# Coupled-oscillator Runge-Kutta scan with FP4 gated feed-forward, normalisation and residual

A Trainium2 kernel in raw Bass, and a series of changes to it. Each change is traced through the code, then its result is given.

A setup block unpacks FP4 weights on the Vector engine, has the Scalar engine write their fp16 high parts and the Vector engine their low parts to `wffn`, and splits the scaled coupling matrix into `wscan`. Sixteen time blocks of sixteen steps then run four Runge-Kutta stages per step: the Scalar engine takes tanh, the Tensor engine multiplies by `wscan` into `scan_ps`, Pool adds the linear terms, and the Vector engine reduces the sum into the next state. While block `k` scans, the feed-forward of block `k - 1` is threaded through its 64 stages by `PE_AT`, with products in `gu_ps` and `y_ps`, followed by an RMS normalisation and a residual add. Named semaphores order the hand-overs between engines inside a block, and `end_of_block` clears those listed in `names` and then runs an all-engine barrier. A final block runs the feed-forward of the last scan block on its own.

## The inputs

The reference program's inputs, by name, type and shape:

~~~text
x: float32 [8, 256, 512]
cond_2048: float32 [8, 512]
L0_cond_coupling: float32 [512, 512]
L0_cond_bias: float32 [512]
L0_ffn_gate_up_packed: int32 [2816, 64]
L0_ffn_gate_up_scales: float16 [4, 2816]
L0_ffn_down_packed: int32 [512, 176]
L0_ffn_down_scales: float16 [11, 512]
~~~

## The kernel

This version passes the check below.

~~~python
from contextlib import ExitStack
import numpy as np
import concourse.bass as bass
from concourse import mybir
F32 = mybir.dt.float32
F16 = mybir.dt.float16
I32 = mybir.dt.int32
ALU = mybir.AluOpType
ACT = mybir.ActivationFunctionType
AX = mybir.AxisListType
B, T, N = 8, 256, 512
I = 1408
P = 128
KT = N // P
CB = KT * B
STEPS = 16
BLOCKS = T // STEPS
STAGES = 4 * STEPS
TOK = STEPS * B
UNITS = I // P
UW = 2 * KT * P + N
DT, EPSILON, ALPHA, BETA, CLAMP = 0.01, 0.08, 0.7, 0.8, 20.0
S = 65536.0
CH = DT / 2
AH = CH * EPSILON
COEF = [CH, 2 * CH, CH / 3]
STAGE_COEF = [0, 0, 1, 2]
def linear_parts():
    r, p, q1, q2, q3, q4, one = np.eye(7)
    a, b = AH, BETA
    p2 = p + a * (q1 + ALPHA * one - b * p)
    p3 = p + a * (q2 + ALPHA * one - b * p2)
    p4 = p + 2 * a * (q3 + ALPHA * one - b * p3)
    p_next = (-p + p2 + 2 * p3 + p4 + a * (q4 + ALPHA * one - b * p4)) / 3
    return np.stack([q1 + CH * (r - p), q1 + CH * (r - p2), q1 + 2 * CH * (r - p3),
                     (-q1 + q2 + 2 * q3 + q4 + CH * (r - p4)) / 3, p_next])
LINEAR = linear_parts()
ROWS = len(LINEAR)
BY_R, BY_P, BY_Q1, BY_Q2, BY_Q3, BY_Q4, BY_ONE = range(7)
CUBE = [-COEF[STAGE_COEF[i]] / (3 * S * S) for i in range(4)]
SHIFT = [(COEF[STAGE_COEF[i]] + LINEAR[i, BY_Q1 + i]) / CUBE[i] for i in range(4)]
W_SCALE = 64.0
H_SCALE = 2.0 ** -9
Y_SCALE = W_SCALE * H_SCALE
FP4_BITS = 2.0 ** 14
EPS = 1e-6
FFN_FIRST, FFN_LAST = 4, 54
GU_PARTS = 3
DOWN_PARTS = 3
def ffn_schedule():
    order = []
    for u in range(UNITS + 1):
        if u < UNITS:
            order += [("gate_up", u, j, 1.0) for j in range(2 * GU_PARTS * KT)]
        if u >= 1:
            order += [("down", u - 1, j, N / 2 / P) for j in range(2 * DOWN_PARTS)]
    total = sum(c for *_, c in order)
    at, done, spent = [[] for _ in range(STAGES)], {}, 0.0
    for kind, u, j, cost in order:
        s = FFN_FIRST + int(spent / total * (FFN_LAST + 1 - FFN_FIRST))
        if kind == "gate_up" and j == 2 * GU_PARTS * KT - 1:
            done[u] = s
        if kind == "down":
            s = max(s, done[u] + 5)
        at[s].append((kind, u, j))
        spent += cost
    return at, done
PE_AT, GATE_UP_AT = ffn_schedule()
LAST_DOWN = max(s for s in range(STAGES) if PE_AT[s])
def program(nc, x, drive, cond_t, coupling_t, bias_t, packed, scales, out):
    ctx = ExitStack()
    def sb(name, shape, dt=F32):
        return ctx.enter_context(nc.sbuf_tensor(name, shape, dt))
    def sem(name):
        return ctx.enter_context(nc.semaphore(name))
    with ctx:
        coup = sb("coup", [P, KT, N])
        wscan = sb("wscan", [P, 3, 2, KT, N], F16)
        hist = sb("hist", [P, KT, STEPS, B])
        q_raw = sb("q_raw", [P, KT, B])
        q_stage = [sb(f"q_stage{i}", [P, KT, B]) for i in (2, 3, 4)]
        p_state = sb("p_state", [P, KT, B])
        p_sum = sb("p_sum", [P, KT, B])
        th = sb("th", [P, KT, 2, B], F16)
        t32 = sb("t32", [P, KT, B])
        q_sq = sb("q_sq", [P, KT, B])
        q_cub = sb("q_cub", [P, KT, B])
        by = {n: sb(f"by_{n}", [P, ROWS, KT, B]) for n in ("drive", "p", "q1", "q2", "q3", "one")}
        term = sb("term", [P, ROWS, KT, B])
        sum_r = sb("sum_r", [P, ROWS, KT, B])
        sum_p = sb("sum_p", [P, ROWS, KT, B])
        sum_q1 = sb("sum_q1", [P, ROWS, KT, B])
        sum_q2 = sb("sum_q2", [P, ROWS, KT, B])
        sum_q3 = sb("sum_q3", [P, ROWS, KT, B])
        bias = sb("bias", [P, KT])
        bias_s = sb("bias_s", [P, KT, B])
        dr = sb("dr", [P, STEPS, KT, B])
        wffn = sb("wffn", [P, UNITS, 2, UW], F16)
        raw = [sb(f"raw{i}", [P, UW], I32) for i in range(2)]
        sc = [sb(f"sc{i}", [P, UW], F16) for i in range(2)]
        nib = sb("nib", [P, UW], I32)
        nib2 = sb("nib2", [P, UW], I32)
        w32 = sb("w32", [P, UW])
        shift = sb("shift", [P, 1], I32)
        xh = sb("xh", [P, KT, TOK], F16)
        xl = sb("xl", [P, KT, TOK], F16)
        silu = [sb(f"silu{i}", [P, TOK]) for i in range(2)]
        h32 = [sb(f"h32_{i}", [P, TOK]) for i in range(2)]
        hh = [sb(f"hh{i}", [P, TOK], F16) for i in range(2)]
        hl = [sb(f"hl{i}", [P, TOK], F16) for i in range(2)]
        junk = sb("junk", [P, N])
        sumsq = sb("sumsq", [P, 1])
        meansq = sb("meansq", [P, 1])
        rinv = sb("rinv", [P, 1])
        mhalf = sb("mhalf", [P, 1])
        xres = sb("xres", [P, N])
        osb = sb("osb", [P, N])
        HALF = 256
        scan_ps = ctx.enter_context(nc.psum_tensor("scan_ps", [P, 4 * HALF], F32))
        gu_ps = [ctx.enter_context(nc.psum_tensor(f"gu_ps{i}", [P, 512], F32)) for i in range(2)]
        y_ps = ctx.enter_context(nc.psum_tensor("y_ps", [P, N], F32))
        prod = scan_ps[:, 0:2 * HALF].rearrange("p (h r) -> p h r", h=2)
        local_ps = scan_ps[:, 2 * HALF:2 * HALF + CB].rearrange("p (c b) -> p c b", b=B)
        three = scan_ps[:, 0:3 * HALF].rearrange("p (k r) -> p r k", k=3)[:, 0:CB, :]
        three = three.rearrange("p (c b) k -> p c b k", b=B)
        stored = sem("stored")
        loaded = sem("loaded")
        raw_in = [sem(f"raw_in{i}") for i in range(2)]
        scan_in = sem("scan_in")
        names = ["q_ready", "tanh_hi", "tanh_32", "tanh_lo", "products", "squared", "cubed", "local_in",
                 "clipped", "pool_local", "pool_link", "dve_link", "p_ready", "r_read", "drive_hi", "drive_lo",
                 "xh_ready", "xl_ready", "gu_ready", "silu_ready", "h32_ready", "hh_ready", "hl_ready", "down_done",
                 "y_ready", "sumsq_ready", "rinv_ready", "out_ready", "xres_in", "osb_free", "dequant",
                 "dq_nib", "dq_w32", "dq_hi", "dq_lo"]
        sems = {n: sem(n) for n in names}
        first_num = min(s.num for s in sems.values())
        last_num = max(s.num for s in sems.values())
        assert last_num - first_num == len(names) - 1
        q_ready, tanh_hi, tanh_32, tanh_lo = (sems[n] for n in names[0:4])
        products, squared, cubed, local_in = (sems[n] for n in names[4:8])
        clipped, pool_local, pool_link, dve_link, p_ready, r_read, drive_hi, drive_lo = (
            sems[n] for n in names[8:16])
        xh_ready, xl_ready, gu_ready, silu_ready, h32_ready, hh_ready, hl_ready, down_done = (
            sems[n] for n in names[16:24])
        y_ready, sumsq_ready, rinv_ready, out_ready, xres_in, osb_free = (sems[n] for n in names[24:30])
        dq_nib, dq_w32, dq_hi, dq_lo = (sems[n] for n in names[31:35])
        def end_of_block():
            nc.gpsimd.sem_clear(range(first_num, last_num + 1))
            nc.all_engine_barrier()
        def gate_up(pe, u, j):
            half, r = divmod(j, GU_PARTS * KT)
            kt, which = divmod(r, GU_PARTS)
            part, tokens = ((0, xh), (0, xl), (1, xh), (1, xl))[which]
            col = (half * KT + kt) * P
            if j == 0 and u >= 2:
                pe.wait_ge(h32_ready, u - 1)
            i = nc.tensor.matmul(gu_ps[u % 2][:, half * P:(half + 1) * P], wffn[:, u, part, col:col + P],
                                 tokens[:, kt, :], start=(r == 0), stop=(r == GU_PARTS * KT - 1))
            if j == 2 * GU_PARTS * KT - 1:
                i.then_inc(gu_ready, 1)
        def down(pe, u, j):
            if j == 0:
                pe.wait_ge(hl_ready, u + 1)
            which, half = divmod(j, 2)
            part, h = ((0, hh), (0, hl), (1, hh), (1, hl))[which]
            cols = slice(half * N // 2, (half + 1) * N // 2)
            i = nc.tensor.matmul(y_ps[:, cols], h[u % 2][:, :], wffn[:, u, part, 2 * KT * P:][:, cols],
                                 start=(u == 0 and j == 0), stop=(u == UNITS - 1 and which == DOWN_PARTS - 1),
                                 skip_group_check=True)
            if j == 2 * DOWN_PARTS - 1:
                i.then_inc(down_done, 1)
        def ffn_silu(act, u):
            act.wait_ge(gu_ready, u + 1)
            if u >= 2:
                act.wait_ge(h32_ready, u - 1)
            nc.scalar.activation(silu[u % 2][:, :], gu_ps[u % 2][:, 0:P], ACT.Silu,
                                 scale=1.0 / W_SCALE).then_inc(silu_ready, 1)
        def ffn_h32(dve, u):
            dve.wait_ge(silu_ready, u + 1)
            if u >= 2:
                dve.wait_ge(hl_ready, u - 1)
            nc.vector.scalar_tensor_tensor(h32[u % 2][:, :], gu_ps[u % 2][:, P:2 * P], H_SCALE / W_SCALE,
                                           silu[u % 2][:, :], ALU.mult, ALU.mult).then_inc(h32_ready, 1)
        def ffn_hh(act, u):
            act.wait_ge(h32_ready, u + 1)
            if u >= 2:
                act.wait_ge(down_done, u - 1)
            nc.scalar.activation(hh[u % 2][:, :], h32[u % 2][:, :], ACT.Copy).then_inc(hh_ready, 1)
        def ffn_hl(dve, u):
            dve.wait_ge(hh_ready, u + 1)
            nc.vector.tensor_tensor(hl[u % 2][:, :], h32[u % 2][:, :], hh[u % 2][:, :],
                                    ALU.subtract).then_inc(hl_ready, 1)
        def hist_high(act, c):
            nc.scalar.activation(xh[:, c, :], hist[:, c].rearrange("p t b -> p (t b)"), ACT.Copy,
                                 scale=1.0 / S).then_inc(xh_ready, 1)
        def hist_low(dve, c):
            dve.wait_ge(xh_ready, c + 1)
            nc.vector.scalar_tensor_tensor(xl[:, c, :], hist[:, c].rearrange("p t b -> p (t b)"), 1.0 / S,
                                           xh[:, c, :], ALU.mult, ALU.subtract).then_inc(xl_ready, 1)
        def norm_sum(act):
            act.wait_ge(down_done, UNITS)
            nc.scalar.activation(junk[:, :], y_ps[:, :], ACT.Square,
                                 accum_out=sumsq[:, 0:1]).then_inc(sumsq_ready, 1)
        def norm_root(pool):
            pool.wait_ge(sumsq_ready, 1)
            nc.gpsimd.tensor_scalar(meansq[:, :], sumsq[:, :], 1.0 / N, EPS * Y_SCALE * Y_SCALE,
                                    ALU.mult, ALU.add).then_inc(rinv_ready, 1)
            pool.wait_ge(rinv_ready, 1)
            nc.gpsimd.tensor_tensor(rinv[:, :], meansq[:, :], mhalf[:, :], ALU.pow).then_inc(rinv_ready, 1)
        def norm_out(dve, n):
            if n == 0:
                dve.wait_ge(rinv_ready, 2)
                dve.wait_ge(xres_in, 16)
                dve.wait_ge(osb_free, 1)
            c = slice(n * P, (n + 1) * P)
            nc.vector.scalar_tensor_tensor(osb[:, c], y_ps[:, c], rinv[:, 0:1], xres[:, c],
                                           ALU.mult, ALU.add).then_inc(out_ready, 1)
        def sp_residual(sp, k):
            sp.wait_ge(stored, 16)
            sp.sem_inc(stored, -16)
            sp.sem_inc(osb_free, 1)
            sp.dma_start(xres[:, :], x_rows(x, k)).then_inc(xres_in, 16)
        def sp_store(sp, k):
            sp.wait_ge(out_ready, KT)
            sp.dma_start(x_rows(out, k), osb[:, :]).then_inc(stored, 16)
        def x_rows(ap, k):
            return ap.rearrange("b (k t) n -> k t b n", t=STEPS)[k]
        with nc.Block() as block:
            @block.sync
            def _(sp):
                sp.dma_start(coup[:, :, :], coupling_t).then_inc(scan_in, 16)
                sp.dma_start(q_raw[:, :, :], cond_t).then_inc(scan_in, 16)
                sp.dma_start(bias[:, :], bias_t).then_inc(scan_in, 16)
                sp.dma_start(dr[:, 0:8, :, :], drive[0]).then_inc(loaded, 16)
                for u in range(UNITS):
                    if u >= 2:
                        sp.wait_ge(dq_lo, u - 1)
                    words = packed[u].unsqueeze(1)
                    sp.dma_start(raw[u % 2][:, :], words.to_broadcast([P // 8, 8, UW])).then_inc(raw_in[u % 2], 16)
                    sp.dma_start(sc[u % 2][:, :], scales[u:u + 1, :].to_broadcast([P, UW])).then_inc(raw_in[u % 2], 16)
                sp.wait_ge(loaded, 16)
            @block.gpsimd
            def _(pool):
                nc.gpsimd.iota(shift[:, :], [[0, 1]], base=0, channel_multiplier=1).then_inc(pool_link, 1)
                for name, column, scale in (("drive", BY_R, S), ("p", BY_P, 1.0), ("q1", BY_Q1, 1.0),
                                            ("q2", BY_Q2, 1.0), ("q3", BY_Q3, 1.0)):
                    for row in range(ROWS):
                        nc.gpsimd.memset(by[name][:, row], float(LINEAR[row, column] * scale))
                nc.gpsimd.memset(mhalf[:, :], -0.5)
            @block.scalar
            def _(act):
                nc.scalar.preload_act_table(ACT.Silu)
                act.wait_ge(scan_in, 48)
                for n, coef in enumerate(COEF):
                    nc.scalar.activation(wscan[:, n, 0], coup[:, :, :], ACT.Copy,
                                         scale=coef * S).then_inc(tanh_hi, 1)
                for u in range(UNITS):
                    act.wait_ge(dq_w32, u + 1)
                    nc.scalar.activation(wffn[:, u, 0, :], w32[:, :], ACT.Copy).then_inc(dq_hi, 1)
            @block.vector
            def _(dve):
                count = [0]
                def link(ins):
                    count[0] += 1
                    ins.then_inc(dve_link, 1)
                    dve.wait_ge(dve_link, count[0])
                dve.wait_ge(scan_in, 48)
                nc.vector.tensor_scalar(p_state[:, :, :], q_raw[:, :, :], S, None, ALU.mult)
                nc.vector.tensor_scalar(hist[:, :, STEPS - 1, :], q_raw[:, :, :], S, None, ALU.mult)
                nc.vector.tensor_scalar(bias_s[:, :, :], bias[:, :].unsqueeze(2).to_broadcast([P, KT, B]), S, None,
                                        ALU.mult)
                dve.wait_ge(pool_link, 1)
                link(nc.vector.tensor_scalar(shift[:, :], shift[:, :], 7, 2, ALU.bitwise_and,
                                             ALU.logical_shift_left))
                link(nc.vector.tensor_copy(q_raw[:, :, :], hist[:, :, STEPS - 1, :]))
                for row in range(ROWS):
                    nc.vector.tensor_scalar(by["one"][:, row], bias_s[:, :, :], float(LINEAR[row, BY_R]),
                                            float(LINEAR[row, BY_ONE] * S), ALU.mult, ALU.add)
                for n, coef in enumerate(COEF):
                    dve.wait_ge(tanh_hi, n + 1)
                    nc.vector.scalar_tensor_tensor(wscan[:, n, 1], coup[:, :, :], coef * S, wscan[:, n, 0],
                                                   ALU.mult, ALU.subtract)
                for u in range(UNITS):
                    dve.wait_ge(raw_in[u % 2], 32 * (u // 2 + 1))
                    link(nc.vector.tensor_scalar(nib[:, :], raw[u % 2][:, :], shift[:, 0:1], 15,
                                                 ALU.logical_shift_right, ALU.bitwise_and))
                    link(nc.vector.scalar_tensor_tensor(nib2[:, :], nib[:, :], 3, nib[:, :],
                                                        ALU.logical_shift_left, ALU.bitwise_or))
                    link(nc.vector.tensor_scalar(nib[:, :], nib2[:, :], 0x47, 9, ALU.bitwise_and,
                                                 ALU.logical_shift_left))
                    fp4 = nib[:, :].bitcast(F16).rearrange("p (n two) -> p n two", two=2)[:, :, 0]
                    nc.vector.scalar_tensor_tensor(w32[:, :], fp4, FP4_BITS * W_SCALE, sc[u % 2][:, :],
                                                   ALU.mult, ALU.mult).then_inc(dq_w32, 1)
                    dve.wait_ge(dq_hi, u + 1)
                    nc.vector.tensor_tensor(wffn[:, u, 1, :], w32[:, :], wffn[:, u, 0, :],
                                            ALU.subtract).then_inc(dq_lo, 1)
                    dve.wait_ge(dq_lo, u + 1)
        end_of_block()
        def time_block(k, ffn):
            with nc.Block() as block:
                @block.sync
                def _(sp):
                    sp.dma_start(dr[:, 8:16, :, :], drive[2 * k + 1]).then_inc(drive_hi, 16)
                    if ffn:
                        sp_residual(sp, k - 1)
                    sp.wait_ge(r_read, 8)
                    sp.dma_start(dr[:, 0:8, :, :], drive[2 * k + 2]).then_inc(drive_lo, 16)
                    sp.wait_ge(drive_lo, 16)
                    if ffn:
                        sp_store(sp, k - 1)
                @block.tensor
                def _(pe):
                    for s in range(STAGES):
                        w = STAGE_COEF[s % 4]
                        pe.wait_ge(tanh_hi, s + 1)
                        for c in range(KT):
                            for kt in range(KT):
                                nc.tensor.matmul(prod[:, 0, c * B:(c + 1) * B],
                                                 wscan[:, w, 1, kt, c * P:(c + 1) * P], th[:, kt, 0, :],
                                                 start=(c == 0 and kt == 0), stop=False, skip_group_check=True)
                        pe.wait_ge(tanh_lo, s + 1)
                        for c in range(KT):
                            for kt in range(KT):
                                last = nc.tensor.matmul(prod[:, :, c * B:(c + 1) * B],
                                                        wscan[:, w, 0, kt, c * P:(c + 1) * P], th[:, kt, :, :],
                                                        start=False, stop=(c == KT - 1 and kt == KT - 1),
                                                        skip_group_check=True)
                        last.then_inc(products, 1)
                        if ffn:
                            for n, (kind, u, j) in enumerate(PE_AT[s]):
                                if kind == "gate_up" and u == 0 and j == 0:
                                    pe.wait_ge(xl_ready, KT)
                                (gate_up if kind == "gate_up" else down)(pe, u, j)
                @block.scalar
                def _(act):
                    for s in range(STAGES):
                        q = q_raw if s % 4 == 0 else q_stage[s % 4 - 1]
                        if s:
                            act.wait_ge(q_ready, s)
                        nc.scalar.activation(th[:, :, 0, :], q[:, :, :], ACT.Tanh,
                                             scale=1.0 / S).then_inc(tanh_hi, 1)
                        nc.scalar.activation(t32[:, :, :], q[:, :, :], ACT.Tanh, scale=1.0 / S).then_inc(tanh_32, 1)
                        if ffn:
                            if s < KT:
                                hist_high(act, s)
                            for u in range(UNITS):
                                if s == GATE_UP_AT[u] + 1:
                                    ffn_silu(act, u)
                                if s == GATE_UP_AT[u] + 3:
                                    ffn_hh(act, u)
                            if s == LAST_DOWN + 1:
                                norm_sum(act)
                @block.vector
                def _(dve):
                    linear = [sum_p[:, 0], sum_q1[:, 1], sum_q2[:, 2], sum_q3[:, 3]]
                    for s in range(STAGES):
                        t, i = divmod(s, 4)
                        before = hist[:, :, (t - 1) % STEPS, :]
                        q = before if i == 0 else q_stage[i - 1][:, :, :]
                        q_next = q_raw if i == 3 else q_stage[i]
                        if i == 0 and t:
                            dve.wait_ge(clipped, t)
                        elif s:
                            dve.wait_ge(q_ready, s)
                        nc.vector.tensor_tensor(q_sq[:, :, :], q, q, ALU.mult).then_inc(squared, 1)
                        dve.wait_ge(squared, s + 1)
                        nc.vector.scalar_tensor_tensor(q_cub[:, :, :], q_sq[:, :, :], SHIFT[i], q,
                                                       ALU.add, ALU.mult).then_inc(cubed, 1)
                        dve.wait_ge(tanh_32, s + 1)
                        nc.vector.tensor_tensor(th[:, :, 1, :], t32[:, :, :], th[:, :, 0, :],
                                                ALU.subtract).then_inc(tanh_lo, 1)
                        dve.wait_ge(cubed, s + 1)
                        dve.wait_ge(pool_local, s + 1)
                        nc.vector.scalar_tensor_tensor(local_ps, q_cub[:, :, :], CUBE[i], linear[i],
                                                       ALU.mult, ALU.add).then_inc(local_in, 1)
                        if i == 3:
                            nc.vector.scalar_tensor_tensor(p_sum[:, :, :], q, float(LINEAR[4, BY_Q4]),
                                                           sum_q3[:, 4], ALU.mult, ALU.add).then_inc(dve_link, 1)
                            dve.wait_ge(dve_link, t + 1)
                            nc.vector.tensor_scalar(p_state[:, :, :], p_sum[:, :, :], -CLAMP * S, CLAMP * S,
                                                    ALU.max, ALU.min).then_inc(p_ready, 1)
                        if ffn:
                            if s < KT:
                                hist_low(dve, s)
                            for u in range(UNITS):
                                if s == GATE_UP_AT[u] + 2:
                                    ffn_h32(dve, u)
                                if s == GATE_UP_AT[u] + 4:
                                    ffn_hl(dve, u)
                            if LAST_DOWN + 3 <= s < LAST_DOWN + 3 + KT:
                                norm_out(dve, s - LAST_DOWN - 3)
                        dve.wait_ge(products, s + 1)
                        dve.wait_ge(local_in, s + 1)
                        nc.vector.tensor_reduce(q_next[:, :, :], three, AX.X, ALU.add).then_inc(q_ready, 1)
                        if i == 3:
                            dve.wait_ge(q_ready, s + 1)
                            if ffn and t == 0:
                                dve.wait_ge(xl_ready, KT)
                            nc.vector.tensor_scalar(hist[:, :, t, :], q_raw[:, :, :], -CLAMP * S, CLAMP * S,
                                                    ALU.max, ALU.min).then_inc(clipped, 1)
                @block.gpsimd
                def _(pool):
                    count = [0]
                    def link(ins):
                        count[0] += 1
                        ins.then_inc(pool_link, 1)
                        pool.wait_ge(pool_link, count[0])
                    def add_times(to, x, name, base, first, signal=link):
                        rows = slice(first, ROWS)
                        wide = x.unsqueeze(1).to_broadcast([P, ROWS - first, KT, B])
                        link(nc.gpsimd.tensor_tensor(term[:, rows], wide, by[name][:, rows], ALU.mult))
                        signal(nc.gpsimd.tensor_tensor(to[:, rows], term[:, rows], base[:, rows], ALU.add))
                    def to_dve(ins):
                        ins.then_inc(pool_local, 1)
                        locals_done[0] += 1
                        pool.wait_ge(pool_local, locals_done[0])
                    locals_done = [0]
                    for t in range(STEPS):
                        if t == 8:
                            pool.wait_ge(drive_hi, 16)
                        wide = dr[:, t].unsqueeze(1).to_broadcast([P, ROWS, KT, B])
                        nc.gpsimd.tensor_tensor(term[:, :], wide, by["drive"][:, :], ALU.mult).then_inc(r_read, 1)
                        pool.wait_ge(r_read, t + 1)
                        link(nc.gpsimd.tensor_tensor(sum_r[:, :], term[:, :], by["one"][:, :], ALU.add))
                        if t:
                            pool.wait_ge(p_ready, t)
                        add_times(sum_p, p_state[:, :, :], "p", sum_r, 0, to_dve)
                        if t:
                            pool.wait_ge(clipped, t)
                        add_times(sum_q1, hist[:, :, (t - 1) % STEPS, :], "q1", sum_p, 1, to_dve)
                        pool.wait_ge(q_ready, 4 * t + 1)
                        add_times(sum_q2, q_stage[0][:, :, :], "q2", sum_q1, 2, to_dve)
                        pool.wait_ge(q_ready, 4 * t + 2)
                        add_times(sum_q3, q_stage[1][:, :, :], "q3", sum_q2, 3, to_dve)
                        if ffn and t == (LAST_DOWN + 1) // 4:
                            norm_root(pool)
            end_of_block()
        time_block(0, ffn=False)
        with nc.Block() as block:
            @block.sync
            def _(sp):
                sp.sem_inc(stored, 16)
        with nc.Fori(1, BLOCKS) as k:
            time_block(k, ffn=True)
        with nc.Block() as block:
            @block.sync
            def _(sp):
                sp_residual(sp, BLOCKS - 1)
                sp_store(sp, BLOCKS - 1)
                sp.wait_ge(stored, 16)
            @block.tensor
            def _(pe):
                pe.wait_ge(xl_ready, KT)
                for u in range(UNITS + 1):
                    if u < UNITS:
                        for j in range(2 * GU_PARTS * KT):
                            gate_up(pe, u, j)
                    if u >= 1:
                        for j in range(2 * DOWN_PARTS):
                            down(pe, u - 1, j)
            @block.scalar
            def _(act):
                for c in range(KT):
                    hist_high(act, c)
                for u in range(UNITS):
                    ffn_silu(act, u)
                    ffn_hh(act, u)
                norm_sum(act)
            @block.vector
            def _(dve):
                for c in range(KT):
                    hist_low(dve, c)
                for u in range(UNITS):
                    ffn_h32(dve, u)
                    ffn_hl(dve, u)
                for n in range(KT):
                    norm_out(dve, n)
            @block.gpsimd
            def _(pool):
                norm_root(pool)
def kernel(x, cond_2048, L0_cond_coupling, L0_cond_bias, L0_ffn_gate_up_packed, L0_ffn_gate_up_scales,
           L0_ffn_down_packed, L0_ffn_down_scales):
    import concourse.bacc as bacc
    from concourse.bass_utils import run_bass_kernel_spmd
    x = np.asarray(x)
    halves = 2 * BLOCKS
    drive = x.reshape(B, halves, T // halves, KT, P).transpose(1, 4, 2, 3, 0)
    drive = np.concatenate([drive, drive[-1:]])
    gu = np.asarray(L0_ffn_gate_up_packed).reshape(2, UNITS, P, KT, P // 8).transpose(1, 4, 0, 3, 2)
    dn = np.asarray(L0_ffn_down_packed).reshape(N, UNITS, P // 8).transpose(1, 2, 0)
    packed = np.concatenate([gu.reshape(UNITS, P // 8, 2 * KT * P), dn], axis=2)
    gus = np.asarray(L0_ffn_gate_up_scales).reshape(KT, 2, UNITS, P).transpose(2, 1, 0, 3)
    scales = np.concatenate([gus.reshape(UNITS, 2 * KT * P), np.asarray(L0_ffn_down_scales)], axis=1)
    arrays = {
        "x": x,
        "drive": drive,
        "cond_t": np.asarray(cond_2048).reshape(B, KT, P).transpose(2, 1, 0),
        "coupling_t": np.asarray(L0_cond_coupling).reshape(N, KT, P).transpose(2, 1, 0),
        "bias_t": np.asarray(L0_cond_bias).reshape(KT, P).T,
        "packed": packed,
        "scales": scales,
    }
    arrays = {name: np.ascontiguousarray(a) for name, a in arrays.items()}
    nc = bacc.Bacc("TRN2", target_bir_lowering=False, num_devices=1)
    args = [nc.dram_tensor(name, a.shape, mybir.dt.from_np(a.dtype), kind="ExternalInput").ap()
            for name, a in arrays.items()]
    out = nc.dram_tensor("out", (B, T, N), F32, kind="ExternalOutput").ap()
    program(nc, *args, out)
    r = run_bass_kernel_spmd(nc, [arrays], core_ids=[0])
    return r.results[0]["out"]
~~~

## The check

Each version is built for the chip and then run in the instruction-level simulator with its race detector on. The run must end, and the outputs must be finite and agree with the reference within bounds. A version can fail by a data race (a PSUM bank conflict among them), a semaphore race, a deadlock, NaN or inf, wrong values, a read of memory that it has not written, or a refusal by the build. The simulator fills memory that was never written with NaN and refuses most reads of bytes that still belong to an earlier tile.

## Change 1, to the kernel above

This one passes the check and is taken as given; a later change starts from it.

~~~diff
--- before.py
+++ after.py
@@ -155,8 +155,8 @@
             if j == 0 and u >= 2:
                 pe.wait_ge(h32_ready, u - 1)
             i = nc.tensor.matmul(gu_ps[u % 2][:, half * P:(half + 1) * P], wffn[:, u, part, col:col + P],
-                                 tokens[:, kt, :], start=(r == 0), stop=(r == GU_PARTS * KT - 1))
-            if j == 2 * GU_PARTS * KT - 1:
+                                 tokens[:, kt, :], start=(r == 0), stop=(r == 3 * KT - 1))
+            if j == 6 * KT - 1:
                 i.then_inc(gu_ready, 1)
         def down(pe, u, j):
             if j == 0:
~~~

## Change 2, on top of change 1

~~~diff
--- before.py
+++ after.py
@@ -51,14 +51,14 @@
     order = []
     for u in range(UNITS + 1):
         if u < UNITS:
-            order += [("gate_up", u, j, 1.0) for j in range(2 * GU_PARTS * KT)]
+            order += [("gate_up", u, j, 1.0) for j in range(6 * KT)]
         if u >= 1:
-            order += [("down", u - 1, j, N / 2 / P) for j in range(2 * DOWN_PARTS)]
+            order += [("down", u - 1, j, N / P) for j in range(3)]
     total = sum(c for *_, c in order)
     at, done, spent = [[] for _ in range(STAGES)], {}, 0.0
     for kind, u, j, cost in order:
         s = FFN_FIRST + int(spent / total * (FFN_LAST + 1 - FFN_FIRST))
-        if kind == "gate_up" and j == 2 * GU_PARTS * KT - 1:
+        if kind == "gate_up" and j == 6 * KT - 1:
             done[u] = s
         if kind == "down":
             s = max(s, done[u] + 5)
@@ -148,9 +148,9 @@
             nc.gpsimd.sem_clear(range(first_num, last_num + 1))
             nc.all_engine_barrier()
         def gate_up(pe, u, j):
-            half, r = divmod(j, GU_PARTS * KT)
-            kt, which = divmod(r, GU_PARTS)
-            part, tokens = ((0, xh), (0, xl), (1, xh), (1, xl))[which]
+            half, r = divmod(j, 3 * KT)
+            kt, which = divmod(r, 3)
+            part, tokens = ((0, xh), (0, xl), (1, xh))[which]
             col = (half * KT + kt) * P
             if j == 0 and u >= 2:
                 pe.wait_ge(h32_ready, u - 1)
@@ -161,13 +161,10 @@
         def down(pe, u, j):
             if j == 0:
                 pe.wait_ge(hl_ready, u + 1)
-            which, half = divmod(j, 2)
-            part, h = ((0, hh), (0, hl), (1, hh), (1, hl))[which]
-            cols = slice(half * N // 2, (half + 1) * N // 2)
-            i = nc.tensor.matmul(y_ps[:, cols], h[u % 2][:, :], wffn[:, u, part, 2 * KT * P:][:, cols],
-                                 start=(u == 0 and j == 0), stop=(u == UNITS - 1 and which == DOWN_PARTS - 1),
-                                 skip_group_check=True)
-            if j == 2 * DOWN_PARTS - 1:
+            part, h = ((0, hh), (0, hl), (1, hh))[j]
+            i = nc.tensor.matmul(y_ps[:, :], h[u % 2][:, :], wffn[:, u, part, 2 * KT * P:UW],
+                                 start=(u == 0 and j == 0), stop=(u == UNITS - 1 and j == 2))
+            if j == 2:
                 i.then_inc(down_done, 1)
         def ffn_silu(act, u):
             act.wait_ge(gu_ready, u + 1)
@@ -389,8 +386,8 @@
                                     ffn_hl(dve, u)
                             if LAST_DOWN + 3 <= s < LAST_DOWN + 3 + KT:
                                 norm_out(dve, s - LAST_DOWN - 3)
+                        dve.wait_ge(local_in, s + 1)
                         dve.wait_ge(products, s + 1)
-                        dve.wait_ge(local_in, s + 1)
                         nc.vector.tensor_reduce(q_next[:, :, :], three, AX.X, ALU.add).then_inc(q_ready, 1)
                         if i == 3:
                             dve.wait_ge(q_ready, s + 1)
@@ -453,10 +450,10 @@
                 pe.wait_ge(xl_ready, KT)
                 for u in range(UNITS + 1):
                     if u < UNITS:
-                        for j in range(2 * GU_PARTS * KT):
+                        for j in range(6 * KT):
                             gate_up(pe, u, j)
                     if u >= 1:
-                        for j in range(2 * DOWN_PARTS):
+                        for j in range(3):
                             down(pe, u - 1, j)
             @block.scalar
             def _(act):
~~~

The change replaces part-count constants with literals, makes each `down` matmul `N` columns wide without `skip_group_check`, and swaps two vector waits. Two things are to be checked: whether the `y_ps` group from its one `start` to its one `stop` accumulates every column across interleaved matmuls, and whether the recomputed `PE_AT` keeps each `down` after its `hl_ready` and every `norm_out` below `STAGES`.

`y_ps` is `[P, N]` F32, 512 columns of 4 bytes: one 2 KiB bank. Three `down` matmuls per unit write `y_ps[:, :]`, 33 over 11 units; `start=(u == 0 and j == 0)` holds on the first, the `stop` condition on the last. The Trainium skill's PSUM page says `first_mm` clears the written bits of its own bank only, and later matmuls add where bits are set. The first matmul sets all 512 columns, the other 32 add, and the matmuls between them write `gu_ps` and `scan_ps`.

Each unit costs 24 + 3 * 4 = 36, so 396 spreads over 51 stages. Unit 10's last `gate_up` starts at cost 371, so `done[10]` is 4 + int(47.78) = 51. `s = max(s, done[u] + 5)` keeps every `down` a stage behind `ffn_hl`, which runs at `GATE_UP_AT[u] + 4`. `LAST_DOWN` is 56, and `norm_out` takes stages 59 to 62, below 64. The swapped waits on `local_in` and `products` both still precede `tensor_reduce`, and neither producer waits for a later Vector instruction.

Verdict: it passes the check.

Result: the version passed the check.

## Change 3, on top of change 2

~~~diff
--- before.py
+++ after.py
@@ -44,9 +44,7 @@
 Y_SCALE = W_SCALE * H_SCALE
 FP4_BITS = 2.0 ** 14
 EPS = 1e-6
-FFN_FIRST, FFN_LAST = 4, 54
-GU_PARTS = 3
-DOWN_PARTS = 3
+FFN_FIRST, FFN_LAST = 4, 56
 def ffn_schedule():
     order = []
     for u in range(UNITS + 1):
@@ -112,6 +110,7 @@
         sumsq = sb("sumsq", [P, 1])
         meansq = sb("meansq", [P, 1])
         rinv = sb("rinv", [P, 1])
+        eps_t = sb("eps_t", [P, 1])
         mhalf = sb("mhalf", [P, 1])
         xres = sb("xres", [P, N])
         osb = sb("osb", [P, N])
@@ -200,8 +199,8 @@
                                  accum_out=sumsq[:, 0:1]).then_inc(sumsq_ready, 1)
         def norm_root(pool):
             pool.wait_ge(sumsq_ready, 1)
-            nc.gpsimd.tensor_scalar(meansq[:, :], sumsq[:, :], 1.0 / N, EPS * Y_SCALE * Y_SCALE,
-                                    ALU.mult, ALU.add).then_inc(rinv_ready, 1)
+            nc.gpsimd.scalar_tensor_tensor(meansq[:, :], sumsq[:, :], 1.0 / N, eps_t[:, :],
+                                           ALU.mult, ALU.add).then_inc(rinv_ready, 1)
             pool.wait_ge(rinv_ready, 1)
             nc.gpsimd.tensor_tensor(rinv[:, :], meansq[:, :], mhalf[:, :], ALU.pow).then_inc(rinv_ready, 1)
         def norm_out(dve, n):
@@ -243,6 +242,7 @@
                                             ("q2", BY_Q2, 1.0), ("q3", BY_Q3, 1.0)):
                     for row in range(ROWS):
                         nc.gpsimd.memset(by[name][:, row], float(LINEAR[row, column] * scale))
+                nc.gpsimd.memset(eps_t[:, :], EPS * Y_SCALE * Y_SCALE)
                 nc.gpsimd.memset(mhalf[:, :], -0.5)
             @block.scalar
             def _(act):
~~~

The change raises `FFN_LAST` to 56, drops two constants, and has `norm_root` add epsilon from a new buffer `eps_t`, with a setup memset. Two things are to be checked: whether `eps_t` holds the scaled epsilon before `norm_root` reads it, and whether all `KT` calls of `norm_out` fall on stages below `STAGES`, so that `out_ready` reaches the count `sp_store` awaits.

The setup block's Pool program runs `nc.gpsimd.memset(eps_t[:, :], EPS * Y_SCALE * Y_SCALE)`, and the `nc.all_engine_barrier()` of `end_of_block` stands between it and every `time_block`. `norm_root` therefore finds the scaled epsilon in place.

The schedule spreads cost 396 over 53 stages. Unit 10's last `gate_up` starts at cost 371, so `done[10]` is 4 + int(49.65) = 53 and `LAST_DOWN` is 53 + 5 = 58. `norm_out` is due at stages 61, 62, 63 and 64, and `range(STAGES)` ends at 63. `out_ready` would reach 3 while `sp.wait_ge(out_ready, KT)` asks for 4: a deadlock, which only a running program can reach.

The build comes before any run. `norm_root` now issues `nc.gpsimd.scalar_tensor_tensor(meansq[:, :], sumsq[:, :], 1.0 / N, eps_t[:, :],` on Pool. A `scalar_tensor_tensor` is legal on the Vector engine alone; `ffn_h32`, `hist_low` and `norm_out` issue theirs through `nc.vector`. `time_block(k, ffn=True)` is the first to emit `norm_root`, and the build refuses the instruction there.

Verdict: the build refuses it.

Result: the version was refused by the build.

~~~text
ValueError: I-8059: Engine Pool is invalid for TensorScalarPtr instruction. Must be DVE. A scalar_tensor_tensor runs only on the Vector engine (DVE), and the compiler refuses the program. Use nc.vector.scalar_tensor_tensor
  line 441, in program: time_block(k, ffn=True)
  line 398, in time_block: @block.gpsimd
  line 433, in _: norm_root(pool)
  line 202, in norm_root: nc.gpsimd.scalar_tensor_tensor(meansq[:, :], sumsq[:, :], 1.0 / N, eps_t[:, :],
~~~

## Change 4, on top of change 2

~~~diff
--- before.py
+++ after.py
@@ -44,9 +44,7 @@
 Y_SCALE = W_SCALE * H_SCALE
 FP4_BITS = 2.0 ** 14
 EPS = 1e-6
-FFN_FIRST, FFN_LAST = 4, 54
-GU_PARTS = 3
-DOWN_PARTS = 3
+FFN_FIRST, FFN_LAST = 4, 56
 def ffn_schedule():
     order = []
     for u in range(UNITS + 1):
@@ -112,6 +110,7 @@
         sumsq = sb("sumsq", [P, 1])
         meansq = sb("meansq", [P, 1])
         rinv = sb("rinv", [P, 1])
+        eps_t = sb("eps_t", [P, 1])
         mhalf = sb("mhalf", [P, 1])
         xres = sb("xres", [P, N])
         osb = sb("osb", [P, N])
@@ -200,8 +199,8 @@
                                  accum_out=sumsq[:, 0:1]).then_inc(sumsq_ready, 1)
         def norm_root(pool):
             pool.wait_ge(sumsq_ready, 1)
-            nc.gpsimd.tensor_scalar(meansq[:, :], sumsq[:, :], 1.0 / N, EPS * Y_SCALE * Y_SCALE,
-                                    ALU.mult, ALU.add).then_inc(rinv_ready, 1)
+            nc.gpsimd.scalar_tensor_tensor(meansq[:, :], sumsq[:, :], 1.0 / N, eps_t[:, :],
+                                           ALU.mult, ALU.add).then_inc(rinv_ready, 1)
             pool.wait_ge(rinv_ready, 1)
             nc.gpsimd.tensor_tensor(rinv[:, :], meansq[:, :], mhalf[:, :], ALU.pow).then_inc(rinv_ready, 1)
         def norm_out(dve, n):
~~~

The change raises `FFN_LAST` to 56, drops two constants, allocates `eps_t`, and has `norm_root` add epsilon from that buffer instead of an immediate. Two things are to be checked: whether some instruction writes the scaled epsilon to `eps_t` before `norm_root` reads it, and whether all `KT` calls of `norm_out` fall on stages below `STAGES`, so that `out_ready` reaches `KT`.

`eps_t` stands on two lines: its allocation `eps_t = sb("eps_t", [P, 1])` and its use as an operand in `norm_root`. The setup Pool program writes `by[name]` and ends on `nc.gpsimd.memset(mhalf[:, :], -0.5)`. The operand would be unwritten memory, which the simulator fills with NaN.

With `FFN_LAST` at 56, cost 396 covers 53 stages, `done[10]` is 4 + int(371 * 53 / 396) = 53, and `LAST_DOWN` is 58. The four `norm_out` calls belong to stages 61 to 64, but the stage loop stops at 63. `out_ready` would stay at 3 under `sp.wait_ge(out_ready, KT)`, which asks for 4.

Both faults need a running program. An earlier one lies in the instruction itself: `nc.gpsimd.scalar_tensor_tensor(meansq[:, :], sumsq[:, :], 1.0 / N, eps_t[:, :],` names Pool as its engine, and only the Vector engine accepts a `scalar_tensor_tensor`. `time_block(0, ffn=False)` leaves `norm_root` out; `time_block(k, ffn=True)` emits it, and the compiler refuses the program there, before `eps_t` is read or `out_ready` counted.

Verdict: the build refuses it.

Result: the version was refused by the build.

~~~text
ValueError: I-8058: Engine Pool is invalid for TensorScalarPtr instruction. Must be DVE. A scalar_tensor_tensor runs only on the Vector engine (DVE), and the compiler refuses the program. Use nc.vector.scalar_tensor_tensor
  line 440, in program: time_block(k, ffn=True)
  line 397, in time_block: @block.gpsimd
  line 432, in _: norm_root(pool)
  line 202, in norm_root: nc.gpsimd.scalar_tensor_tensor(meansq[:, :], sumsq[:, :], 1.0 / N, eps_t[:, :],
~~~
